# A change to a kernel

A Trainium2 kernel in raw Bass. Each change is traced through the code before it is run; then its result is given, and at the end why.

## The inputs

The reference program's inputs, by name, type and shape:

~~~text
x: float32 [4, 512, 512]
ctx_1024: float32 [4, 512, 256]
L0_attn_w_qkv: float32 [512, 1536]
L0_attn_w_o: float32 [512, 512]
L0_xattn_in_proj_w: float32 [512, 256]
L0_xattn_conv_w: float32 [512, 4]
L0_xattn_conv_b: float32 [512]
L0_xattn_x_proj_w: float32 [48, 512]
L0_xattn_dt_proj_w: float32 [512, 16]
L0_xattn_dt_proj_b: float32 [512]
L0_xattn_A_log: float32 [512, 16]
L0_xattn_D: float32 [512]
L0_ffn_w_fc: float32 [2048, 512]
L0_ffn_w_proj: float32 [512, 2048]
~~~

## The kernel

This version passes the check below. Parts that the changes do not touch are left out, as marked.

~~~python
from contextlib import ExitStack
import concourse.bass as bass
from concourse import mybir
F32 = mybir.dt.float32
F32R = mybir.dt.float32r
BF16 = mybir.dt.bfloat16
ALU = mybir.AluOpType
ACT = mybir.ActivationFunctionType
AX = mybir.AxisListType
P = 128
B, L, DM = 4, 512, 512
NH, HD = 16, 32
HALF = HD // 2
DC, DS, DR, TAPS = 256, 16, 16, 4
FF = 4 * DM
LT = L // P
ET = DM // P
KD = DM // P
KC = DC // P
FT = FF // P
EPS = 1e-5
EPS_Q = 1e-6
Q_B = 128.0
MASKED = -1e30
SLOTS = B * 8
CH = 256
# ... lines 27 to 88 stand in the diff
 'xc': [-17.4],
 'xt': [-1.6],
# ... lines 91 to 99 left out
def schedule():
    out = []
    def add(start, times, name=lambda kind, n: (kind, n)):
        for kind, at in times.items():
            out.extend((start + t, (kind, *name(kind, n))) for n, t in enumerate(at))
# ... lines 105 to 109 left out
    for s in range(SLOTS):
        start = SLOT * s
        add(start, {k: v for k, v in ATTN.items() if s or k != "stack"},
            lambda kind, n: (s, n) if kind in ("s", "e", "t") else (s,))
# ... lines 114 to 137 stand in the diff
        'dt': 0.2,
# ... lines 139 to 151 stand in the diff
        'ot': 0},
 'act': {'ln1b': 0.8,
         'inproj': 1.8,
         'xproj': 2.8,
         'ct': 3,
         'dt': 1,
# ... lines 158 to 164 stand in the diff
         'pv': 1,
         'ot': 1},
 'dve': {'s': 1,
         'ln1b': -0.8,
# ... lines 169 to 178 stand in the diff
         'proj': 5.9,
         'ln1a': -0.2,
         'ln2a': 0,
         'xa': -1,
# ... lines 183 to 197 stand in the diff
        at = {item: n for n, item in enumerate(items)}
        for kind in {item[0] for item in items}:
# ... lines 200 to 219 left out
def chunk_uses():
    holds, number, last = [], {}, {}
    for item in ORDER["pe"]:
        kind, *a = item
        if kind not in ("rot", "v", "wo"):
            continue
        key = (kind, a[0], a[1])
        if key not in number:
            number[key] = len(holds)
            holds.append(a[1] + {"rot": 0, "v": 4, "wo": 6}[kind])
        last[number[key]] = item
    return holds, number, last
# ... lines 232 to 246 stand in the diff
    return sum(x[0] == kind for x in items[:items.index(item)])
def layer_kernel(nc, t_in, out):
    sems = {}
    with ExitStack() as ctx:
        base = [(nc.sbuf_base + 31) // 32 * 32]
        def sb(name, shape, dt=F32):
            size = 4 if dt in (F32, F32R) else 2
            n = size
            for d in shape[1:]:
                n *= d
            at = base[0]
            base[0] += (n + 31) // 32 * 32
            assert base[0] <= nc.sbuf_usable_end, (name, base[0], nc.sbuf_usable_end)
            return nc.alloc_sbuf_tensor_at(name, shape, dt, offset=at)
        def sem(name):
            sems[name] = ctx.enter_context(nc.semaphore(name))
            return sems[name]
        ident = sb("ident", [P, P])
        ones = sb("ones", [P, P])
        neg_half = sb("neg_half", [P, 4])
# ... lines 267 to 277 left out
        a_neg = sb("a_neg", [P, ET, DS])
# ... lines 279 to 288 stand in the diff
        xr = sb("xr", [P, LT, DM])
# ... lines 290 to 297 stand in the diff
        gam = sb("gam", [P, 2])
# ... lines 299 to 303 left out
        fh = sb("fh", [P, 4, 16])
# ... lines 305 to 315 left out
        late = base[0]
        base[0] = early
        raw = [sb("raw_fc", [P, 4, FF])]
        base[0] = early
# ... lines 320 to 356 stand in the diff
        const_in = {group: sem(f"const_in_{group}") for group in ("basic", "inproj", "rotary", "scan")}
# ... lines 358 to 361 left out
        bc_in = [sem(f"bc_in{i}") for i in range(BC_RING)]
# ... lines 363 to 369 stand in the diff
        da_zero = sem("da_zero")
        m_full = sem("m_full")
        m_free = {"act": sem("m_free_act"), "dve": sem("m_free_dve")}
# ... lines 373 to 379 left out
        du_ready = sem("du_ready")
# ... lines 381 to 383 left out
        da_ready = sem("da_ready")
# ... lines 385 to 392 stand in the diff
        t_full = sem("t_full")
        p_ready = sem("p_ready")
        ln2_var = sem("ln2_var")
        ln2_rstd = sem("ln2_rstd")
        ln2_ready = sem("ln2_ready")
        gate_ready = sem("gate_ready")
# ... lines 399 to 405 stand in the diff
        fx_var = sem("fx_var")
# ... lines 407 to 410 left out
        tr_free = sem("tr_free")
# ... lines 412 to 419 left out
        y_ready = sem("y_ready")
# ... lines 421 to 427 left out
        def consts(eng, *groups):
            for group in groups:
                eng.wait_ge(const_in[group], 16 * len(CONSTS[group]))
        def piece(j):
# ... lines 432 to 447 stand in the diff
                eng.wait_ge(m_free[who], count)
        def emptied(eng, n):
            who, count = FREED[n]
            eng.wait_ge(m_free[who], count)
# ... lines 452 to 456 left out
        def ring_free(r):
            if r >= 2:
                p, n = divmod(r - 2, 10)
                if n < 5:
# ... lines 461 to 470 stand in the diff
            def done(self, ins):
                ins.then_inc(self.s, 1)
                self.n += 1
# ... lines 474 to 482 left out
        def _(sp):
# ... lines 484 to 488 left out
            for item in ORDER["sp"]:
# ... lines 490 to 531 left out
                elif kind == "stack":
# ... lines 533 to 537 left out
                    for h in range(2):
# ... lines 539 to 541 left out
                        for dst, rows, src in ((q_st, (0, 64), q), (q_st, (64, 128), q), (k_st, (0, 64), k),
                                               (k_st, (64, 96), k[32:64]), (k_st, (96, 128), k[0:32])):
# ... lines 544 to 556 stand in the diff
                        sp.wait_ge(m_full, TASK["v", B - 1, 1, 1] + 1)
                        sp.wait_ge(lo_ready, 4 * B)
# ... lines 559 to 576 stand in the diff
                    sp.wait_ge(y_ready, t + 1)
                    sp.dma_start(out[t // LT, t % LT], y_out[:, t % 2, :]).then_inc(y_stored[t % 2], 16)
# ... lines 579 to 581 left out
        def _(pool):
# ... lines 583 to 590 left out
            for kind, *a in ORDER["pool"]:
                if kind == "dbu":
                    j, = a
                    b, n, h, e = piece(j)
                    i = DS * b + n
# ... lines 596 to 602 stand in the diff
                    b, et = a
                    i = ET * b + et
                    pool.wait_ge(delta_ready, i + 1)
# ... lines 606 to 612 stand in the diff
# ... lines 613 to 615 left out
# ... lines 616 to 623 stand in the diff
                    i = LT * b + t
                    pool.wait_ge(ln1_var, i + 1)
                    nc.gpsimd.tensor_tensor(rstd[:, i % 2], mv[:, i % 2, 1:2], neg_half[:, 0:1], ALU.pow)\
                        .then_inc(ln1_rstd, 1)
# ... lines 628 to 634 stand in the diff
                    pool.wait_ge(fx_var, 2 * t + n + 1)
                    nc.gpsimd.tensor_tensor(fx[:, t % 4, 2 + n:3 + n], fx[:, t % 4, 4 + n:5 + n],
                                            neg_half[:, 0:1], ALU.pow).then_inc(fx_pow, 1)
# ... lines 638 to 643 left out
        def _(act):
# ... lines 645 to 648 left out
            for kind, *a in ORDER["act"]:
                if kind == "exp":
# ... lines 651 to 654 left out
                    if j:
                        act.wait_ge(scan_done, j)
                    else:
# ... lines 658 to 664 stand in the diff
                    b, h = a
                    e = 2 * ENTRIES * b + h
                    act.wait_ge(u_ready, ET * b + 2 * h + 2)
# ... lines 668 to 672 left out
                    ins.then_inc(skip_ready, 1)
                elif kind == "ht":
                    r, tb = a
# ... lines 676 to 685 stand in the diff
                    act.wait_ge(m_full, n + 1)
                    if b and t == 0:
                        act.wait_ge(m_full, TASK["v", b - 1, 1, 1] + 1)
# ... lines 689 to 709 left out
                elif kind == "xproj":
# ... lines 711 to 716 left out
                    nc.scalar.activation(x_dbl[:], M[n % 2][0:DR + 2 * DS, :], ACT.Copy).then_inc(m_free["act"], 1)
                elif kind == "ct":
                    b, = a
# ... lines 720 to 726 stand in the diff
                    b, et = a
                    n = TASK[kind, b, et]
                    act.wait_ge(m_full, n + 1)
# ... lines 730 to 786 left out
                elif kind == "ot":
# ... lines 788 to 790 left out
                    nc.scalar.activation(o_t[:, g % 4, :], M[n % 2], ACT.Copy).then_inc(m_free["act"], 1)
                elif kind == "gate":
                    b, et = a
# ... lines 794 to 802 stand in the diff
                    if kind == "xt":
                        dst = xq_hi[:, t % 2]
# ... lines 805 to 817 stand in the diff
                    act.wait_ge(fc_full, 4 * t + n + 1)
                    if t >= 2:
                        act.wait_ge(tr_full, TURN["ht_ffn", t - 2, 3] + 1)
# ... lines 821 to 830 stand in the diff
                        .then_inc(wsum_ready, 1)
                elif kind == "hn":
# ... lines 833 to 838 left out
        def _(pe):
# ... lines 840 to 843 left out
            for kind, *a in ORDER["pe"]:
# ... lines 845 to 942 left out
                elif kind == "pv":
# ... lines 944 to 956 left out
                    mm.then_inc(m_full, 1)
# ... lines 958 to 974 stand in the diff
# ... lines 975 to 993 left out
                elif kind == "ot":
# ... lines 995 to 998 left out
                    for i in range(LT):
                        mm = nc.tensor.transpose(M[n % 2][:, P * i:P * i + P], o_n[:, g % 2, i, :], ident[:])
# ... lines 1001 to 1020 stand in the diff
                    if kind == "xt":
                        pe.wait_ge(xq_done, t + 1)
                        src = xq[:, t % 2, :]
# ... lines 1024 to 1035 stand in the diff
                    pe.wait_ge(tr_free, TURN["xt", t] + 1)
# ... lines 1037 to 1041 left out
                    for d in range(KD):
                        for m, part in enumerate((xq_hi, xq_lo)):
                            mm = nc.tensor.matmul(UP[n % 2], part[:, t % 2, d, :], t_fc[:, d, 512 * n:512 * n + 512],
                                                  start=(d == 0 and m == 0), stop=(d == KD - 1 and m == 1))
# ... lines 1046 to 1060 stand in the diff
        def _(dve):
# ... lines 1062 to 1071 left out
            for kind, *a in ORDER["dve"]:
# ... lines 1073 to 1080 left out
                elif kind == "ht":
# ... lines 1082 to 1085 left out
# ... lines 1086 to 1098 stand in the diff
# ... lines 1099 to 1125 left out
                elif kind == "delta":
                    b, et = a
                    i = ET * b + et
                    dve.wait_ge(sp_ready, i + 1)
# ... lines 1130 to 1136 stand in the diff
                    own.settle()
# ... lines 1138 to 1174 left out
                elif kind == "on":
# ... lines 1176 to 1183 left out
                    v.tensor_tensor(o_n[:, g % 2].rearrange("p t (h c) -> p t h c", h=4),
                                    M[n % 2].rearrange("p (t h c) -> p t h c", t=LT, h=4),
                                    z.unsqueeze(3).to_broadcast([P, LT, 4, HD]), ALU.mult).then_inc(m_free["dve"], 1)
                elif kind == "wo":
                    b, c, tt = a
# ... lines 1189 to 1202 stand in the diff
                    own.settle()
                    v.tensor_scalar(ve2[:], mv2[:, :, 1], EPS, None, ALU.add).then_inc(ln2_var, 1)
# ... lines 1205 to 1227 stand in the diff
                    own.done(v.tensor_scalar(nthr[:, w:w + 1], g, EPS_Q, -0.5, ALU.add, ALU.mult))
# ... lines 1229 to 1236 stand in the diff
                    v.tensor_scalar(low[:], raw[w][:, c, :], nthr[:, w:w + 1], None, ALU.is_lt).then_inc(tern_done, 1)
# ... lines 1238 to 1257 left out
                elif kind == "xc":
# ... lines 1259 to 1262 left out
                    own.settle()
# ... lines 1264 to 1270 stand in the diff
                    own.settle()
                    scales(f, 0)
                    v.tensor_scalar(x, x, f[:, 10:11], Q_B, ALU.mult, ALU.min).then_inc(xq_done, 1)
                elif kind in ("xt", "ht_ffn"):
# ... lines 1275 to 1280 left out
                    else:
                        part = slice(4 * a[1], 4 * a[1] + 4)
# ... lines 1283 to 1290 stand in the diff
                    dve.wait_ge(gelu_done, 4 * t + n + 1)
# ... lines 1292 to 1320 left out
                elif kind == "proj":
                    t, = a
# ... lines 1323 to 1329 stand in the diff
    pos = np.arange(L, dtype=np.float32)
# ... lines 1331 to 1372 left out
    t_in = {k[3:]: nc.dram_tensor(k, v.shape, mybir.dt.from_np(v.dtype), kind="ExternalInput").ap()
            for k, v in arrays.items()}
# ... lines 1375 to 1378 left out
~~~

## The check

Each version is built for the chip and then run in the instruction-level simulator with its race detector on. The run must end, and the outputs must be finite and agree with the reference within bounds. A version can fail by a data race, a semaphore race, a deadlock, NaN or inf, wrong values, a read of memory that it has not written, or a refusal by the build. The simulator fills memory that was never written with NaN and refuses most reads of bytes that still belong to an earlier tile.

## Change 1, to the kernel above

~~~diff
--- before.py
+++ after.py
@@ -27,62 +27,67 @@
 STATES = B * DS
 ENTRIES = DS + 1
 HB_RING, BC_RING = 4, 4
-XF = 7
+XF = 8
 P_AT = [0, 512, 1024, 896]
 Q_AT = [0, 128, 384, 768]
 P_W = 1280
 STEP = 12
-SLOT = 2 * STEP
-BATCH = 8 * SLOT
-TILE_STEP = 12
-FFN_START = SLOT * SLOTS + 24
+BATCH = DS * STEP
+SLOT = 18
+AHEAD = 12
+FFN_START = 602
+TILE_STEP = 15
+TAIL_START = BATCH * B + 66
+TAIL_STEP = 12
+TAIL_LOAD = -20
 STATE = {'exp': [-3, 3], 'dbu': [-10, -5], 'scan': [0, 6], 'ht': [7.6, 8.8, 10, 11.2]}
 SKIP = {'skip': [-9, -8], 'ht': [0.4, 1.4, 2.4, 3.4]}
-ATTN = {'stack': [-15], 's': [0, 2, 4, 6, 8], 'e': [1.5, 3.5, 5.5, 7.5, 9.5], 't': [10.5, 12, 13.5, 15, 16.5], 'pv': [19]}
-QUOTIENT = {'on': [23], 'ot': [25]}
-BEFORE = [{'xload': [-187.4, -187, -184, -181.2],
+ATTN = {'stack': [-12],
+ 's': [0, 1.6, 3.2, 4.8, 6.4],
+ 'e': [1.2, 2.8, 4.4, 6, 7.6],
+ 't': [8.4, 9.6, 10.8, 12, 13.2],
+ 'pv': [15]}
+QUOTIENT = {'on': [18], 'ot': [20]}
+FRONT = [{'xload': [-187.4, -187, -184, -181.2],
   'ln1a': [-189, -188.8, -183.8, -178.2],
   'ln1b': [-186, -185.8, -180.4, -174.8],
-  'cload': [-189.4],
+  'rot': [-159.4, -151.8, -145.2, -131.4, 10, 13, 20, 23],
+  'hi': [-149.6, -130.4, 15, 25],
+  'lo': [-145.2, -129, 17, 27],
+  'v': [-126, -121.2, 27, 30],
+  'stack': [-122.4]},
+ {'xload': [-134, -130, -112, -109.5],
+  'ln1a': [-131, -127, -110, -107],
+  'ln1b': [-111.5, -109, -105, -102],
+  'rot': [-97, -93, -80, -76, -50, -46, -32, -28],
+  'hi': [-88, -71, -41, -23],
+  'lo': [-85, -68, -38, -20],
+  'v': [-14, -10, 6, 9]}]
+SSM_FRONT = [{'cload': [-189.4],
   'inproj': [-172, -165.8, -157.2, -149.2],
   'silu': [-162.4, -160, -151.4, -144.6],
   'xproj': [-138.8],
   'ct': [-136],
   'bcload': [-40, -28, -16, -4, 8, 20, 32, 44, 56, 68, 80, 92, 104, 116, 128, 140],
-  'rot': [-159.4, -151.8, -145.2, -131.4, 21.8, 24, 43, 47.2],
-  'hi': [-149.6, -130.4, 26.4, 48.2],
-  'lo': [-145.2, -129, 28.4, 50],
   'dt': [-124, -117.6, -112, -106],
   'delta': [-126, -112.2, -106, -100],
-  'du': [-118.8, -108.4, -102, -96],
-  'v': [-126, -121.2, 36, 50.6],
-  'stack': [-122.4]},
- {'xload': [-182.6, -178, -136.6, -133],
-  'ln1a': [-158, -152, -136, -132.4],
-  'ln1b': [-140, -137, -133, -131],
-  'cload': [-190],
-  'inproj': [-172, -158, -146, -134],
-  'silu': [-104, -103.6, -103.2, -102.8],
-  'xproj': [-98],
-  'ct': [-96],
+  'du': [-118.8, -108.4, -102, -96]},
+ {'cload': [-190],
+  'inproj': [-184, -174, -164, -154],
+  'silu': [-148.4, -148, -147.6, -147.2],
+  'xproj': [-144],
+  'ct': [-142],
   'bcload': [-40, -28, -16, -4, 8, 20, 32, 44, 56, 68, 80, 92, 104, 116, 128, 140],
-  'rot': [-127.6, -122, -113, -108, -48, -43, -32, -27],
-  'hi': [-118, -105, -38, -22],
-  'lo': [-115, -102, -35, -19],
-  'dt': [-92, -82, -72, -62],
-  'delta': [-90, -80, -70, -60],
-  'du': [-87, -77, -67, -57],
-  'v': [-16, -10.2, 9, 13]}]
-AFTER = {'resid': [-6],
- 'wo': [4, 6, 8, 10],
- 'ln2a': [15],
- 'ln2b': [18],
- 'gate': [23, 25.5, 28, 30.5],
+  'dt': [-114, -110, -106, -102],
+  'delta': [-112.5, -108.5, -104.5, -100.5],
+  'du': [-111, -107, -103, -99]}]
+ATTN_END = {'resid': [1.5], 'wo': [4, 6, 8, 10], 'ln2a': [15], 'ln2b': [18]}
+SSM_END = {'gate': [23, 25.5, 28, 30.5],
  'gt': [24, 26.5, 29, 31.5],
  'xadd': [36, 38, 40, 42],
  'x2store': [37.5, 39.5, 41.5, 43.5]}
-WEIGHTS = [{'fwload': [-0.2], 'wsum': [18.8, 27.8, 33, 53], 'wtot': [64.8], 'tern': [71, 89.4, 97, 109.6]},
- {'fwload': [168.5], 'wsum': [176.5, 178.5, 180.9, 181.8], 'wtot': [182.6], 'tern': [184.4, 188, 188.9, 192.1]}]
+WEIGHTS = [{'fwload': [482], 'wsum': [490, 498, 506, 514], 'wtot': [518], 'tern': [522, 536, 548, 562]},
+ {'fwload': [574], 'wsum': [586, 588, 590, 592], 'wtot': [594], 'tern': [596, 600, 604, 608]}]
 TILE = {'fxload': [-32.6],
  'xa': [-19.5],
  'xb': [-19.3],
@@ -114,24 +119,25 @@
         if s % 2:
             add(start, QUOTIENT, lambda kind, n: (s // 2,))
     for b in range(B):
-        start = BATCH * b
         args = {
             "cload": lambda n: (b,), "xproj": lambda n: (b,), "ct": lambda n: (b,), "stack": lambda n: (0,),
             "rot": lambda n: (b, n // 2, n % 2), "v": lambda n: (b, n // 2, n % 2),
             "bcload": lambda n: (DS * b + n,), "resid": lambda n: (b,), "ln2a": lambda n: (b,),
             "ln2b": lambda n: (b,), "wo": lambda n: (b, n // 2, n % 2),
         }
-        add(start, BEFORE[min(b, 1)], lambda kind, n: args.get(kind, lambda n: (b, n))(n))
-        add(start + BATCH, AFTER, lambda kind, n: args.get(kind, lambda n: (b, n))(n))
+        for start, times in ((8 * SLOT * b, FRONT[min(b, 1)]), (BATCH * b, SSM_FRONT[min(b, 1)]),
+                             (8 * SLOT * (b + 1), ATTN_END), (BATCH * (b + 1), SSM_END)):
+            add(start, times, lambda kind, n: args.get(kind, lambda n: (b, n))(n))
     for w in range(2):
-        add(SLOT * (SLOTS - 7), WEIGHTS[w], lambda kind, n: (w, n) if kind in ("wsum", "tern") else (w,))
+        add(0, WEIGHTS[w], lambda kind, n: (w, n) if kind in ("wsum", "tern") else (w,))
     for t in range(B * LT):
         times = {**TILE, **FIRST_TILE} if t == 0 else TILE
-        add(FFN_START + TILE_STEP * t, {**times, "fxload": [max(times["fxload"][0], -TILE_STEP * (t + 1))]},
-            lambda kind, n: (t, n) if kind in ("fc", "ht_ffn", "hn", "hq") else (t,))
+        start = FFN_START + TILE_STEP * t if t < AHEAD else TAIL_START + TAIL_STEP * (t - AHEAD)
+        if t >= AHEAD:
+            times = {**times, "fxload": [TAIL_LOAD]}
+        add(start, times, lambda kind, n: (t, n) if kind in ("fc", "ht_ffn", "hn", "hq") else (t,))
     return out
-LAG = {'pe': {'first': -0.05,
-        'ln1b': -0.4,
+LAG = {'pe': {'ln1b': -0.4,
         'inproj': 0,
         'xproj': 1.4,
         'ct': 2,
@@ -139,13 +145,13 @@
         'rot': 0,
         'v': -2,
         'wo': 0.4,
-        'gt': 1.4,
+        'gt': 0.5,
         's': 0,
         't': 0,
-        'xt': 3.1,
+        'xt': 0.5,
         'fc': 0.7,
         'ht_ffn': -0.9,
-        'wtot': 1.9,
+        'wtot': 0.5,
         'proj': 3.2,
         'pv': 0,
         'on': 0,
@@ -158,7 +164,7 @@
          'v': -0.2,
          't': 1,
          'ht': 0.5,
-         'xt': 1.3,
+         'xt': 1.0,
          'fc': 2.4,
          'ht_ffn': -1,
          'hn': -0.6,
@@ -169,10 +175,10 @@
          'inproj': 4.2,
          'rot': 1.6,
          'wo': 2.2,
-         'gt': 2.8,
+         'gt': 1.6,
          'ht': 0.6,
-         'wtot': 1.1,
-         'xt': 0.7,
+         'wtot': 1.2,
+         'xt': 1.6,
          'fc': 3.6,
          'ht_ffn': 0.7,
          'hn': 0.6,
@@ -183,15 +189,17 @@
          'xb': 0.4,
          'hstat': 0.1,
          'on': 1},
- 'pool': {'ln1a': -0.4, 'ln2a': 0.2, 'xa': 0.2, 'xb': 1.3, 'hstat': -3.4, 'lo': -0.8},
+ 'pool': {'ln1a': -0.4, 'ln2a': 0.2, 'xa': 0.2, 'xb': 1.3, 'hstat': 0.3, 'lo': -0.8},
  'sp': {'xproj': 6, 'lo': -1.6, 'proj': 2.5}}
+PARTS = ((0, 1, 2, 3), (2, 3, 0, 1))
 IN_PARTS = ("rot", "v", "wo")
 def order(engine):
     lag = LAG[engine]
     placed = [(t + lag.get(item[0], 0), item) for t, item in schedule()]
+    items = [item for _, item in sorted(placed, key=lambda x: x[0])]
     if engine == "pe":
-        placed += [(t + lag["first"], ("first", item)) for t, item in placed if item[0] in IN_PARTS]
-    return [item for _, item in sorted(placed, key=lambda x: x[0])]
+        items = [x for item in items for x in ((("first", item), item) if item[0] in IN_PARTS else (item,))]
+    return items
 ORDER = {engine: order(engine) for engine in LAG}
 def check_order():
     for items in ORDER.values():
@@ -232,15 +240,27 @@
 CHUNK, CHUNK_OF, LAST_USER = chunk_uses()
 LOAD_AFTER = {item: c + 2 for c, item in LAST_USER.items() if c + 2 < len(CHUNK)}
 EMPTIED_BY = {"ln1b": "act", "inproj": "act", "xproj": "act", "ct": "act", "dt": "act", "v": "act", "pv": "act",
-              "ot": "act", "on": "dve", "rot": "dve", "wo": "dve", "gt": "dve", "wtot": "dve"}
+              "ot": "act", "on": "dve", "rot": "dve", "wo": "dve"}
 TASK = {item: n for n, item in enumerate(x for x in ORDER["pe"] if x[0] in EMPTIED_BY)}
 FREED = {}
 for _who in ("act", "dve"):
     for _n, _item in enumerate(x for x in ORDER[_who] if EMPTIED_BY.get(x[0]) == _who):
         FREED[TASK[_item]] = (_who, _n + 1)
+Y_ITEMS = [x for x in ORDER["pe"] if x[0] in ("ht", "gt", "wtot")]
+Y_TURN = {item: n for n, item in enumerate(Y_ITEMS)}
+def y_reader(item):
+    return "act" if item[0] == "ht" and item[1] % ENTRIES == 0 else "dve"
+Y_FREED = {}
+for _who in ("act", "dve"):
+    for _n, _item in enumerate(x for x in ORDER[_who] if x in Y_TURN and y_reader(x) == _who):
+        Y_FREED[_item] = (_who, _n + 1)
 TURNS = [x for x in ORDER["pe"] if x[0] in ("xt", "ht_ffn")]
 assert all([x for x in ORDER[e] if x[0] in ("xt", "ht_ffn")] == TURNS for e in ("act", "dve"))
 TURN = {item: n for n, item in enumerate(TURNS)}
+TR_BANK = [n % 2 if x[1] >= AHEAD else 0 for n, x in enumerate(TURNS)]
+TR_BEFORE = [max((m for m in range(n) if TR_BANK[m] == bank), default=None) for n, bank in enumerate(TR_BANK)]
+DOWN_BANK = [t % 2 if t >= AHEAD else 0 for t in range(B * LT)]
+DOWN_BEFORE = [max((m for m in range(t) if DOWN_BANK[m] == bank), default=None) for t, bank in enumerate(DOWN_BANK)]
 SCRATCH = [x[:3] for x in ORDER["pe"] if x[0] == "dt" or (x[0] == "rot" and x[3] == 0)]
 def earlier(engine, kind, item):
     items = ORDER[engine]
@@ -279,10 +299,13 @@
         stats = sb("stats", [P, 2, 6])
         mv = sb("mv", [P, 2, 2])
         rstd = sb("rstd", [P, 2, 1])
+        w_ring_at = base[0]
         w_ring = sb("w_ring", [P, 2, KD, CH])
+        y_acc_at = base[0]
         y_acc = sb("y_acc", [P, 2, LT, DM])
         x_dbl = sb("x_dbl", [DR + 2 * DS, L])
         m_col = sb("m_col", [P, LT, 2])
+        o_t_at = base[0]
         o_t = sb("o_t", [P, ET, L])
         o_n = sb("o_n", [P, 2, LT, P])
         z_sum = sb("z_sum", [P, 2, 4, LT, 4])
@@ -290,8 +313,8 @@
         stats2 = sb("stats2", [P, LT, 6])
         mv2 = sb("mv2", [P, LT, 2])
         ve2 = sb("ve2", [P, LT])
-        rstd2 = sb("rstd2", [P, LT])
-        nmr2 = sb("nmr2", [P, LT])
+        rstd2 = sb("rstd2", [P, 2, LT])
+        nmr2 = sb("nmr2", [P, 2, LT])
         gate = sb("gate", [P, 2, L])
         ct = sb("ct", [P, 2, LT, DS])
         w_sum = sb("w_sum", [P, 2, 4])
@@ -320,37 +343,52 @@
         t_fc = sb("t_fc", [P, KD, FF], F32R)
         low = sb("low", [P, FF], BF16)
         assert base[0] <= late
+        y_out_at = base[0]
         base[0] = late
-        delta = sb("delta", [P, 2, ET, L])
-        du = sb("du", [P, 2, ET, L])
+        du_1 = sb("du_1", [P, ET, L])
+        delta_1 = sb("delta_1", [P, ET, L])
+        weights_at = base[0]
+        delta = [sb("delta_0", [P, ET, L]), delta_1]
+        du = [sb("du_0", [P, ET, L]), du_1]
         q_st = sb("q_st", [P, 2, 2, L], F32R)
         k_st = sb("k_st", [P, 2, 2, L], F32R)
-        u = sb("u", [P, ET, L])
-        hb = sb("hb", [P, HB_RING, 2, L])
+        tiles_at = base[0]
         v_sb = sb("v_sb", [P, LT, DM])
         p_t = sb("p_t", [P, 2, P_W])
         p_q = sb("p_q", [P, 2, P_W])
+        u_at = base[0]
+        u = sb("u", [P, ET, L])
+        hb = sb("hb", [P, HB_RING, 2, L])
         b_bc = sb("b_bc", [P, BC_RING, L])
-        base[0] = late
+        base[0] = weights_at
         raw.append(sb("raw_pr", [P, 4, FF]))
-        base[0] = late
+        base[0] = weights_at
         t_pr = sb("t_pr", [P, FT, DM], F32R)
+        assert base[0] <= tiles_at
+        base[0] = tiles_at
         xf = sb("xf", [P, XF, DM])
         xq = sb("xq", [P, 2, DM])
         xq_hi = sb("xq_hi", [P, 2, KD, P], F32R)
         xq_lo = sb("xq_lo", [P, 2, KD, P], F32R)
+        assert base[0] <= u_at
+        xr = [xr, xr, xr, sb("xr_last", [P, LT, DM])]
+        base[0] = y_out_at
+        y_out = sb("y_out", [P, 2, DM])
+        assert base[0] <= late
+        base[0] = w_ring_at
         h_sb = sb("h_sb", [P, 2, FF])
+        base[0] = y_acc_at
+        hq_lo = sb("hq_lo", [P, FT, P], F32R)
+        base[0] = o_t_at
         hq_hi = sb("hq_hi", [P, FT, P], F32R)
-        hq_lo = sb("hq_lo", [P, FT, P], F32R)
-        y_out = sb("y_out", [P, 2, DM])
         ps = ctx.enter_context(nc.psum_tensor("ps", [P, 8, 512], F32))
         M = [ps[:, 0, :], ps[:, 1, :]]
         R = [ps[:, 2, :], ps[:, 3, :]]
         da = ps[:, 4:6, :]
         Y = [ps[:, 6, :], ps[:, 7, :]]
         UP = [ps[:, 2, :], ps[:, 3, :]]
-        TR = [ps[:, 4, :], ps[:, 5, :]]
-        DOWN = [ps[:, 6, :], ps[:, 7, :]]
+        TR = [ps[:, 0, :], ps[:, 4, :]]
+        DOWN = [ps[:, 1, :], ps[:, 5, :]]
         qk_d = nc.dram_tensor("qk_d", [B, 2, NH, 4, HALF, L], F32, kind="Internal").ap()
         bc_d = nc.dram_tensor("bc_d", [B, DS, L], F32, kind="Internal").ap()
         x2_d = nc.dram_tensor("x2_d", [B, LT, P, DM], F32, kind="Internal").ap()
@@ -363,7 +401,7 @@
         resid_in = sem("resid_in")
         hl_stored = sem("hl_stored")
         bc_stored = sem("bc_stored")
-        x2_stored = sem("x2_stored")
+        x2_stored = [sem(f"x2_stored{i}") for i in range(LT)]
         pool_set = sem("pool_set")
         a_exp = sem("a_exp")
         a_ready = sem("a_ready")
@@ -385,8 +423,8 @@
         dbu_ready = sem("dbu_ready")
         scan_done = sem("scan_done")
         skip_ready = sem("skip_ready")
-        ht_full = sem("ht_full")
-        ht_free = {"act": sem("ht_free_act"), "dve": sem("ht_free_dve")}
+        y_full = sem("y_full")
+        y_free = {"act": sem("y_free_act"), "dve": sem("y_free_dve")}
         s_full = sem("s_full")
         max_done = sem("max_done")
         e_done = sem("e_done")
@@ -399,7 +437,7 @@
         xadd_done = sem("xadd_done")
         act_own = sem("act_own")
         dve_own = sem("dve_own")
-        fw_in = [sem("fw_in0"), sem("fw_in1")]
+        fw_in = [[sem(f"fw_in{w}{c}") for c in range(4)] for w in range(2)]
         wsum_ready = sem("wsum_ready")
         tern_done = sem("tern_done")
         xf_in = [sem(f"xf_in{i}") for i in range(XF)]
@@ -432,16 +470,22 @@
             i, h = divmod(j, 2)
             b, n = divmod(i, DS)
             return b, n, h, 2 * (ENTRIES * b + 1 + n) + h
-        def ht_taken(eng, q):
-            r, tb = divmod(q, LT)
-            b, k = divmod(r, ENTRIES)
-            if k == 0:
-                eng.wait_ge(ht_free["act"], LT * b + tb + 1)
-            else:
-                eng.wait_ge(ht_free["dve"], LT * (DS * b + k - 1) + tb + 1)
+        def y_filled(eng, item):
+            eng.wait_ge(y_full, Y_TURN[item] + 1)
+        def y_taken(eng, item):
+            who, count = Y_FREED[item]
+            eng.wait_ge(y_free[who], count)
+        def y_bank(item):
+            return Y[Y_TURN[item] % 2]
         def hb_free(eng, e):
             if e >= HB_RING:
-                eng.wait_ge(ht_full, LT * ((e - HB_RING) // 2 + 1))
+                y_filled(eng, ("ht", (e - HB_RING) // 2, LT - 1))
+        def delta_over(eng, b):
+            eng.wait_ge(da_ready, 2 * DS * (b + 1))
+        def attention_over(eng):
+            emptied(eng, TASK["wo", B - 1, 1, 1])
+            emptied(eng, TASK["pv", SLOTS - 1])
+            emptied(eng, TASK["ot", SLOTS // 2 - 1])
         def freed(eng, n):
             if n >= 2:
                 who, count = FREED[n - 2]
@@ -461,10 +505,6 @@
                     nc.tensor.wait_ge(e_done, 5 * p + n + 1)
                 else:
                     nc.tensor.wait_ge(p_ready, 5 * p + n - 4)
-        def slots_over(eng):
-            emptied(eng, TASK["pv", SLOTS - 1])
-            eng.wait_ge(ht_full, LT * ENTRIES * B)
-            eng.wait_ge(ht_free["dve"], LT * STATES)
         class Own:
             def __init__(self, eng, s):
                 self.eng, self.s, self.n = eng, s, 0
@@ -544,13 +584,18 @@
                             sp.dma_start(dst[rows[0]:rows[1], p % 2, h, :].bitcast(F32), src).then_inc(stack_in[p % 2], 16)
                 elif kind == "resid":
                     b, = a
-                    if b:
-                        sp.wait_ge(x2_stored, 16 * LT * b)
-                    sp.dma_start(xr[:], t_in["x"][b].rearrange("t p n -> p t n")).then_inc(resid_in, 16)
+                    if b and b < B - 1:
+                        for n in range(LT):
+                            sp.wait_ge(x2_stored[n], 16 * b)
+                    if b == B - 1:
+                        sp.wait_ge(skip_ready, 2 * B)
+                        sp.wait_ge(du_ready, ET * B)
+                        sp.wait_ge(m_full, TASK["xproj", B - 1] + 1)
+                    sp.dma_start(xr[b][:], t_in["x"][b].rearrange("t p n -> p t n")).then_inc(resid_in, 16)
                 elif kind == "x2store":
                     b, t = a
                     sp.wait_ge(xadd_done, LT * b + t + 1)
-                    sp.dma_start(x2_d[b, t], xr[:, t, :]).then_inc(x2_stored, 16)
+                    sp.dma_start(x2_d[b, t], xr[b][:, t, :]).then_inc(x2_stored[t], 16)
                 elif kind == "fwload":
                     w, = a
                     if w == 0:
@@ -559,18 +604,20 @@
                         sp.wait_ge(delta_ready, ET * B)
                         sp.wait_ge(hl_stored, 64 * 4 * B)
                         sp.wait_ge(conv_done, 3 * ET * B)
-                    else:
-                        sp.wait_ge(dbu_ready, 2 * STATES)
-                        sp.wait_ge(da_ready, 2 * STATES)
-                    for c in range(4):
-                        sp.dma_start(raw[w][:, c, :], t_in[("w_fc", "w_pr")[w]][:, FF * c:FF * c + FF]).then_inc(fw_in[w], 16)
+                    for c in PARTS[w]:
+                        if w and c >= 2:
+                            sp.wait_ge(s_full, 5 * SLOTS)
+                        elif w:
+                            sp.wait_ge((da_ready, dbu_ready)[c], 2 * DS * (B - 1))
+                        sp.dma_start(raw[w][:, c, :], t_in[("w_fc", "w_pr")[w]][:, FF * c:FF * c + FF])\
+                            .then_inc(fw_in[w][c], 16)
                 elif kind == "fxload":
                     t, = a
-                    sp.wait_ge(x2_stored, 16 * LT * (t // LT + 1))
+                    sp.wait_ge(x2_stored[t % LT], 16 * (t // LT + 1))
                     if t >= XF:
                         sp.wait_ge(y_ready, t - XF + 1)
                     else:
-                        sp.wait_ge(s_full, 5 * SLOTS)
+                        sp.wait_ge(m_full, TASK["pv", SLOTS - 1] + 1)
                     sp.dma_start(xf[:, t % XF, :], x2_d[t // LT, t % LT]).then_inc(xf_in[t % XF], 16)
                 elif kind == "proj":
                     t, = a
@@ -596,7 +643,7 @@
                     pool.wait_ge(du_ready, ET * (b + 1))
                     pool.wait_ge(bc_in[i % BC_RING], 16 * (i // BC_RING + 1))
                     hb_free(pool, e)
-                    nc.gpsimd.tensor_tensor(hb[:, e % HB_RING], du[:, b % 2, 2 * h:2 * h + 2, :],
+                    nc.gpsimd.tensor_tensor(hb[:, e % HB_RING], du[b % 2][:, 2 * h:2 * h + 2, :],
                                             b_bc[:, i % BC_RING, :].unsqueeze(1).to_broadcast([P, 2, L]),
                                             ALU.mult).then_inc(dbu_ready, 1)
                 elif kind == "du":
@@ -606,7 +653,7 @@
                     pool.wait_ge(u_ready, i + 1)
                     if b >= 2:
                         pool.wait_ge(dbu_ready, 2 * DS * (b - 1))
-                    nc.gpsimd.tensor_tensor(du[:, b % 2, et, :], delta[:, b % 2, et, :], u[:, et, :], ALU.mult)\
+                    nc.gpsimd.tensor_tensor(du[b % 2][:, et, :], delta[b % 2][:, et, :], u[:, et, :], ALU.mult)\
                         .then_inc(du_ready, 1)
                 elif kind == "lo":
                     b, n = a
@@ -616,8 +663,8 @@
                 elif kind == "xadd":
                     b, t = a
                     pool.wait_ge(gate_ready, ET * (b + 1))
-                    emptied(pool, TASK["gt", b, ET - 1])
-                    nc.gpsimd.tensor_tensor(xr[:, t, :], xr[:, t, :], y_acc[:, b % 2, t, :], ALU.add)\
+                    y_taken(pool, ("gt", b, ET - 1))
+                    nc.gpsimd.tensor_tensor(xr[b][:, t, :], xr[b][:, t, :], y_acc[:, b % 2, t, :], ALU.add)\
                         .then_inc(xadd_done, 1)
                 elif kind == "ln1a":
                     b, t = a
@@ -628,7 +675,7 @@
                 elif kind == "ln2a":
                     b, = a
                     pool.wait_ge(ln2_var, b + 1)
-                    nc.gpsimd.tensor_tensor(rstd2[:], ve2[:], neg_half[:], ALU.pow).then_inc(ln2_rstd, 1)
+                    nc.gpsimd.tensor_tensor(rstd2[:, b % 2], ve2[:], neg_half[:], ALU.pow).then_inc(ln2_rstd, 1)
                 elif kind in ("xa", "xb"):
                     t, = a
                     n = (kind == "xb")
@@ -658,7 +705,7 @@
                         act.wait_ge(da_zero, 1)
                     for m in range(2):
                         et = 2 * h + m
-                        ins = nc.scalar.activation(da[:, m, 1:L], delta[:, b % 2, et, 1:L], ACT.Exp,
+                        ins = nc.scalar.activation(da[:, m, 1:L], delta[b % 2][:, et, 1:L], ACT.Exp,
                                                    scale=a_neg[:, et, n:n + 1])
                     ins.then_inc(da_ready, 1)
                 elif kind == "skip":
@@ -676,10 +723,10 @@
                     b, k = divmod(r, ENTRIES)
                     if k:
                         continue
-                    act.wait_ge(ht_full, LT * r + tb + 1)
+                    y_filled(act, (kind, r, tb))
                     if b >= 2:
                         act.wait_ge(xadd_done, LT * (b - 1))
-                    nc.scalar.activation(y_acc[:, b % 2, tb, :], Y[tb % 2], ACT.Copy).then_inc(ht_free["act"], 1)
+                    nc.scalar.activation(y_acc[:, b % 2, tb, :], y_bank((kind, r, tb)), ACT.Copy).then_inc(y_free["act"], 1)
                 elif kind == "ln1b":
                     b, t = a
                     n = TASK[kind, b, t]
@@ -720,7 +767,7 @@
                     n = TASK[kind, b]
                     act.wait_ge(m_full, n + 1)
                     if b >= 2:
-                        act.wait_ge(ht_free["dve"], LT * DS * (b - 1))
+                        y_taken(act, ("ht", ENTRIES * (b - 1) - 1, LT - 1))
                     nc.scalar.activation(ct[:, b % 2], M[n % 2][:, 0:LT * DS].rearrange("p (t n) -> p t n", t=LT),
                                          ACT.Copy).then_inc(m_free["act"], 1)
                 elif kind == "dt":
@@ -794,9 +841,9 @@
                     i = ET * b + et
                     act.wait_ge(ln2_ready, b + 1)
                     if i >= 2:
-                        act.wait_ge(m_full, TASK["gt", (i - 2) // ET, (i - 2) % ET] + 1)
-                    nc.scalar.activation(gate[:, i % 2, :], xr[:, et, :], ACT.Silu, bias=nmr2[:, et:et + 1],
-                                         scale=rstd2[:, et:et + 1]).then_inc(gate_ready, 1)
+                        y_filled(act, ("gt", (i - 2) // ET, (i - 2) % ET))
+                    nc.scalar.activation(gate[:, i % 2, :], xr[b][:, et, :], ACT.Silu, bias=nmr2[:, b % 2, et:et + 1],
+                                         scale=rstd2[:, b % 2, et:et + 1]).then_inc(gate_ready, 1)
                 elif kind in ("xt", "ht_ffn"):
                     t = a[0]
                     tr = TURN[(kind, *a)]
@@ -805,13 +852,13 @@
                         if t >= 2:
                             act.wait_ge(fc_full, 4 * (t - 1))
                         else:
-                            slots_over(act)
+                            attention_over(act)
                     else:
                         dst = hq_hi[:, 4 * a[1]:4 * a[1] + 4]
                         if t:
                             act.wait_ge(proj_full, t)
                     act.wait_ge(tr_full, tr + 1)
-                    nc.scalar.activation(dst, TR[tr % 2].rearrange("p (k n) -> p k n", n=P), ACT.Copy)\
+                    nc.scalar.activation(dst, TR[TR_BANK[tr]].rearrange("p (k n) -> p k n", n=P), ACT.Copy)\
                         .then_inc(tr_hi, 1)
                 elif kind == "fc":
                     t, n = a
@@ -821,10 +868,12 @@
                     nc.scalar.activation(h_sb[:, t % 2, 512 * n:512 * n + 512], UP[n % 2], ACT.Gelu,
                                          scale=fx[:, t % 4, 12:13]).then_inc(gelu_done, 1)
                 elif kind == "wsum":
-                    w, c = a
-                    act.wait_ge(fw_in[w], 64)
-                    if w or c:
-                        act.wait_ge(wsum_ready, 4 * w + c)
+                    w, n = a
+                    c = PARTS[w][n]
+                    act.wait_ge(fw_in[w][c], 16)
+                    i = 4 * w + n
+                    if i:
+                        act.wait_ge(wsum_ready, i)
                     if w:
                         act.wait_ge(tern_done, 8)
                     nc.scalar.activation(low[:], raw[w][:, c, :], ACT.Abs, accum_out=w_sum[:, w, c:c + 1])\
@@ -958,17 +1007,17 @@
                 elif kind == "ht":
                     r, tb = a
                     b, k = divmod(r, ENTRIES)
-                    q = LT * r + tb
+                    q = Y_TURN[kind, r, tb]
                     if k:
                         pe.wait_ge(scan_done, 2 * (DS * b + k))
                     else:
                         pe.wait_ge(skip_ready, 2 * b + 2)
                     if q >= 2:
-                        ht_taken(pe, q - 2)
+                        y_taken(pe, Y_ITEMS[q - 2])
                     for et in range(ET):
                         mm = nc.tensor.transpose(Y[q % 2][:, P * et:P * et + P],
                                                  hb[:, (2 * r + et // 2) % HB_RING, et % 2, P * tb:P * tb + P], ident[:])
-                    mm.then_inc(ht_full, 1)
+                    mm.then_inc(y_full, 1)
                 elif kind == "wo":
                     b, c, tt = a
                     wc, n = CHUNK_OF[kind, b, c], TASK[(kind, *a)]
@@ -1001,20 +1050,20 @@
                     mm.then_inc(m_full, 1)
                 elif kind == "gt":
                     b, et = a
-                    n = TASK[kind, b, et]
+                    q = Y_TURN[kind, b, et]
                     pe.wait_ge(gate_ready, ET * b + et + 1)
-                    freed(pe, n)
+                    y_taken(pe, Y_ITEMS[q - 2])
                     for lt in range(LT):
-                        mm = nc.tensor.transpose(M[n % 2][:, P * lt:P * lt + P],
+                        mm = nc.tensor.transpose(Y[q % 2][:, P * lt:P * lt + P],
                                                  gate[:, (ET * b + et) % 2, P * lt:P * lt + P], ident[:])
-                    mm.then_inc(m_full, 1)
+                    mm.then_inc(y_full, 1)
                 elif kind == "wtot":
                     w, = a
-                    n = TASK[kind, w]
+                    q = Y_TURN[kind, w]
                     pe.wait_ge(wsum_ready, 4 * (w + 1))
-                    freed(pe, n)
-                    nc.tensor.matmul(M[n % 2][:, 0:4], ones[:], w_sum[:, w, :], start=True, stop=True)\
-                        .then_inc(m_full, 1)
+                    y_taken(pe, Y_ITEMS[q - 2])
+                    nc.tensor.matmul(Y[q % 2][:, 0:4], ones[:], w_sum[:, w, :], start=True, stop=True)\
+                        .then_inc(y_full, 1)
                 elif kind in ("xt", "ht_ffn"):
                     t = a[0]
                     tr = TURN[(kind, *a)]
@@ -1024,12 +1073,14 @@
                     else:
                         pe.wait_ge(hq_done, 2 * t + a[1] // 2 + 1)
                         src = h_sb[:, t % 2, 512 * a[1]:512 * a[1] + 512]
-                    if tr >= 2:
-                        pe.wait_ge(tr_free, tr - 1)
+                    if TR_BEFORE[tr] is not None:
+                        pe.wait_ge(tr_free, TR_BEFORE[tr] + 1)
+                    elif TR_BANK[tr] == 0:
+                        attention_over(pe)
                     else:
                         pe.wait_ge(scan_done, 2 * STATES)
                     for d in range(4):
-                        mm = nc.tensor.transpose(TR[tr % 2][:, P * d:P * d + P], src[:, P * d:P * d + P], ident[:])
+                        mm = nc.tensor.transpose(TR[TR_BANK[tr]][:, P * d:P * d + P], src[:, P * d:P * d + P], ident[:])
                     mm.then_inc(tr_full, 1)
                 elif kind == "fc":
                     t, n = a
@@ -1046,15 +1097,17 @@
                     mm.then_inc(fc_full, 1)
                 elif kind == "proj":
                     t, = a
-                    if t >= 2:
-                        pe.wait_ge(y_ready, t - 1)
+                    if DOWN_BEFORE[t] is not None:
+                        pe.wait_ge(y_ready, DOWN_BEFORE[t] + 1)
+                    elif DOWN_BANK[t] == 0:
+                        attention_over(pe)
                     else:
-                        pe.wait_ge(ht_free["dve"], LT * STATES)
+                        pe.wait_ge(scan_done, 2 * STATES)
                     pe.wait_ge(tern_done, 16)
                     pe.wait_ge(tr_free, TURN["ht_ffn", t, 3] + 1)
                     for k in range(FT):
                         for m, part in enumerate((hq_hi, hq_lo)):
-                            mm = nc.tensor.matmul(DOWN[t % 2], part[:, k, :], t_pr[:, k, :],
+                            mm = nc.tensor.matmul(DOWN[DOWN_BANK[t]], part[:, k, :], t_pr[:, k, :],
                                                   start=(k == 0 and m == 0), stop=(k == FT - 1 and m == 1))
                     mm.then_inc(proj_full, 1)
         @block.vector
@@ -1086,13 +1139,11 @@
                     n = k - 1
                     if n == 0:
                         emptied(dve, TASK["ct", b])
-                        dve.wait_ge(ht_free["act"], LT * b + tb + 1)
-                    else:
-                        dve.wait_ge(ht_free["dve"], LT * (DS * b + n - 1) + tb + 1)
-                    dve.wait_ge(ht_full, LT * r + tb + 1)
+                    y_taken(dve, (kind, r - 1, tb))
+                    y_filled(dve, (kind, r, tb))
                     y = y_acc[:, b % 2, tb, :]
-                    v.scalar_tensor_tensor(out=y, in0=Y[tb % 2], scalar=ct[:, b % 2, tb, n:n + 1], in1=y,
-                                           op0=ALU.mult, op1=ALU.add).then_inc(ht_free["dve"], 1)
+                    v.scalar_tensor_tensor(out=y, in0=y_bank((kind, r, tb)), scalar=ct[:, b % 2, tb, n:n + 1], in1=y,
+                                           op0=ALU.mult, op1=ALU.add).then_inc(y_free["dve"], 1)
                 elif kind == "ln1a":
                     b, t = a
                     i = LT * b + t
@@ -1130,7 +1181,7 @@
                     if b >= 2:
                         dve.wait_ge(da_ready, 2 * DS * (b - 1))
                         dve.wait_ge(du_ready, ET * (b - 2) + et + 1)
-                    d = delta[:, b % 2, et, :]
+                    d = delta[b % 2][:, et, :]
                     own.done(v.tensor_scalar(d, tmp[:, 1, :], 1.0, 1.0, ALU.add, ALU.subtract))
                     own.settle()
                     own.done(v.tensor_tensor(d, tmp[:, 1, :], d, ALU.subtract))
@@ -1189,14 +1240,14 @@
                     n = TASK[(kind, *a)]
                     dve.wait_ge(resid_in, 16 * (b + 1))
                     dve.wait_ge(m_full, n + 1)
-                    dst = xr[:, 2 * tt:2 * tt + 2, CH * c:CH * c + CH]
+                    dst = xr[b][:, 2 * tt:2 * tt + 2, CH * c:CH * c + CH]
                     v.tensor_tensor(dst, M[n % 2].rearrange("p (t n) -> p t n", t=2), dst, ALU.add)\
                         .then_inc(m_free["dve"], 1)
                 elif kind == "ln2a":
                     b, = a
                     emptied(dve, TASK["wo", b, 1, 1])
                     for t in range(LT):
-                        own.done(v.bn_stats(stats2[:, t], xr[:, t, :]))
+                        own.done(v.bn_stats(stats2[:, t], xr[b][:, t, :]))
                     own.settle()
                     for t in range(LT):
                         own.done(v.bn_aggr(mv2[:, t], stats2[:, t]))
@@ -1205,23 +1256,21 @@
                 elif kind == "ln2b":
                     b, = a
                     dve.wait_ge(ln2_rstd, b + 1)
-                    v.scalar_tensor_tensor(out=nmr2[:], in0=mv2[:, :, 0], scalar=-1.0, in1=rstd2[:],
+                    v.scalar_tensor_tensor(out=nmr2[:, b % 2], in0=mv2[:, :, 0], scalar=-1.0, in1=rstd2[:, b % 2],
                                            op0=ALU.mult, op1=ALU.mult).then_inc(ln2_ready, 1)
                 elif kind == "gt":
                     b, et = a
-                    n = TASK[kind, b, et]
-                    dve.wait_ge(ht_free["dve"], LT * DS * (b + 1))
-                    dve.wait_ge(m_full, n + 1)
+                    y_taken(dve, ("ht", ENTRIES * (b + 1) - 1, LT - 1))
+                    y_filled(dve, (kind, b, et))
                     dst = y_acc[:, b % 2, :, P * et:P * et + P]
-                    v.tensor_tensor(dst, M[n % 2].rearrange("p (t n) -> p t n", t=LT), dst, ALU.mult)\
-                        .then_inc(m_free["dve"], 1)
+                    v.tensor_tensor(dst, y_bank((kind, b, et)).rearrange("p (t n) -> p t n", t=LT), dst, ALU.mult)\
+                        .then_inc(y_free["dve"], 1)
                 elif kind == "wtot":
                     w, = a
-                    n = TASK[kind, w]
                     g = gam[:, w:w + 1]
-                    dve.wait_ge(m_full, n + 1)
-                    v.tensor_reduce(g, M[n % 2][:, 0:4], AX.X, ALU.add).then_inc(m_free["dve"], 1)
-                    emptied(dve, n)
+                    y_filled(dve, (kind, w))
+                    v.tensor_reduce(g, y_bank((kind, w))[:, 0:4], AX.X, ALU.add).then_inc(y_free["dve"], 1)
+                    y_taken(dve, (kind, w))
                     own.done(v.tensor_scalar(g, g, 1.0 / (DM * FF), None, ALU.mult))
                     own.settle()
                     own.done(v.tensor_scalar(thr[:, w:w + 1], g, EPS_Q, 0.5, ALU.add, ALU.mult))
@@ -1229,8 +1278,8 @@
                     own.done(v.tensor_scalar(gam_q[:, w:w + 1], g, 1.0 / Q_B, None, ALU.mult))
                     own.settle()
                 elif kind == "tern":
-                    w, c = a
-                    n = 4 * w + c
+                    w, n = a
+                    c, n = PARTS[w][n], 4 * w + n
                     dst = (t_fc[:, c, :], t_pr[:, 4 * c:4 * c + 4, :].rearrange("p a n -> p (a n)"))[w]
                     if n:
                         dve.wait_ge(tern_done, 2 * n)
@@ -1264,7 +1313,7 @@
                     if t >= 2:
                         dve.wait_ge(tr_full, TURN["xt", t - 2] + 1)
                     else:
-                        slots_over(dve)
+                        attention_over(dve)
                     own.done(v.tensor_scalar(x, xf[:, t % XF, :], f[:, 0:1], f[:, 7:8], ALU.subtract, ALU.mult))
                     own.settle()
                     own.done(v.tensor_reduce(f[:, 8:9], x, AX.X, ALU.max, apply_absolute_value=True))
@@ -1283,8 +1332,10 @@
                         hi, dst = hq_hi[:, part], hq_lo[:, part]
                         if t:
                             dve.wait_ge(proj_full, t)
+                        else:
+                            dve.wait_ge(xadd_done, LT * (B - 1))
                     dve.wait_ge(tr_hi, tr + 1)
-                    v.scalar_tensor_tensor(out=dst, in0=TR[tr % 2].rearrange("p (k n) -> p k n", n=P), scalar=-Q_B,
+                    v.scalar_tensor_tensor(out=dst, in0=TR[TR_BANK[tr]].rearrange("p (k n) -> p k n", n=P), scalar=-Q_B,
                                            in1=hi.bitcast(F32), op0=ALU.max, op1=ALU.subtract).then_inc(tr_free, 1)
                 elif kind == "fc":
                     t, n = a
@@ -1323,7 +1374,7 @@
                     dve.wait_ge(proj_full, t + 1)
                     if t >= 2:
                         dve.wait_ge(y_stored[t % 2], 16 * (t // 2))
-                    v.scalar_tensor_tensor(out=y_out[:, t % 2, :], in0=DOWN[t % 2], scalar=fh[:, t % 4, 12:13],
+                    v.scalar_tensor_tensor(out=y_out[:, t % 2, :], in0=DOWN[DOWN_BANK[t]], scalar=fh[:, t % 4, 12:13],
                                            in1=xf[:, t % XF, :], op0=ALU.mult, op1=ALU.add).then_inc(y_ready, 1)
 def constants():
     import numpy as np
~~~

### Trace

1. Hunks in order.
- Constants, times and `LAG`: `XF` becomes 8. FFN tiles 0 to 11 start at 602 with step 15, tiles 12 to 15 at 834 with step 12. Attention and SSM get separate clocks. `PARTS` reorders the second weight load.
- `order`: a `first` item now sits directly before its PE item.
- Tables: `gt` and `wtot` move from M to Y (`Y_TURN`, `Y_FREED`). `TR_BANK` and `DOWN_BANK` choose banks.
- SBUF: marks `w_ring_at`, `y_acc_at`, `o_t_at`. `rstd2`/`nmr2` are doubled, `delta`/`du` become lists, `xr[3]` is separate, and `h_sb`, `hq_lo`, `hq_hi`, `y_out` are re-placed.
- PSUM: TR is banks 0 and 4, DOWN is banks 1 and 5.
- Semaphores: `x2_stored` per t, `fw_in` per chunk, `y_full`/`y_free`.
- Engine bodies follow these names.

2. Late overlay, in bytes per partition. `du_1` and `delta_1` take 16384, then `weights_at`. `delta_0`, `du_0`, `q_st` and `k_st` are 8192 each, so `tiles_at` is `weights_at` + 32768. `raw_pr` is 4·2048·4 = 32768 and `t_pr` is 16·512·4 = 32768, so both fit exactly. From `tiles_at`: `v_sb` 8192, `p_t` 10240, `p_q` 10240, total 28672. The replacing set is `xf` 16384, `xq` 4096, `xq_hi` 4096, `xq_lo` 4096, also 28672. `assert base[0] <= u_at` holds with equality, and `xr_last` (8192) lies exactly on `u`.

3. Is `xr_last` loaded while `u` is live? The `resid` item for b = 3 waits `skip_ready` 8, `du_ready` 16 and `m_full` past `xproj` of batch 3. Those cover the printed uses of `u` on Pool and the skip and projection stages. No fault shows here.

4. Does `raw_pr` land on live data? Chunks run 2, 3, 0, 1. Chunks 2 and 3 cover `q_st`, `k_st` and wait `s_full` 160. Chunk 0 covers `delta_0` and waits `da_ready` 96; chunk 1 covers `du_0` and waits `dbu_ready` 96. Batches 0 and 2 are the only users of slot 0, and 96 counts batches 0 to 2. Closed. Each chunk has its own `fw_in`, waited to 16, so no partial DMA count is trusted.

5. `xf` over `v_sb` and `p_t`: `sp.wait_ge(m_full, TASK["pv", SLOTS - 1] + 1)` puts the load after the last `pv` matmul. `xq` and `xq_hi` use `attention_over`. Closed.

6. PSUM. TR bank 0 and DOWN bank 1 reuse M. First use waits for the last `wo`, `pv` and `ot` to be emptied. Tiles 12 on alternate with the old `da` banks; their first use waits `scan_done` 128, and `TR_BEFORE`/`DOWN_BEFORE` guard later uses. Tile 0 transposes use only bank 0, with `tr_free` of the preceding turn. Closed.

7. Y turns. PE waits for `Y_ITEMS[q - 2]`, by reader. A `ht` with k = 0 is emptied by ACT, all others by DVE, matching the `y_free` increments. The DVE accumulation waits for the previous `ht` of the same tb. `gt` waits for the batch's last `ht`. `gate` waits `y_filled` of the `gt` two back. Counts close.

8. `x2_stored[t]` receives 16 per batch. Tile 11 needs index 3 at 48, stored near 619.5; tile 12 needs 64 at index 0, whose store is near 805.5, before the load near 814. No cycle appears among the printed waits.

9. The early overlays. `w_ring` is `[P, 2, KD, CH]` F32: 2·4·256·4 = 8192 bytes. So `y_acc_at` = `w_ring_at` + 8192. `h_sb` is `[P, 2, FF]` at `w_ring_at`: 2·2048·4 = 16384 bytes. Slot 0 covers `w_ring`; slot 1 covers `y_acc_at` to `y_acc_at` + 8192. `hq_lo` is `[P, FT, P]` at `y_acc_at`: 16·128·4 = 8192 bytes. Hence `h_sb[:, 1, :]` and `hq_lo` are the same bytes, and both also lie on `y_acc` slot 0. `hq_hi` on `o_t` is 8192 on 8192, clear of this.

10. Does the overlap harm odd tiles by themselves? For t = 1, `hq_lo` part a occupies 2048a to 2048a + 2048, the same bytes as `h_sb[1]` columns 512a to 512a + 512. PE transposes that part, ACT waits `tr_full`, and DVE waits `tr_hi` before writing. Alone, an odd tile works in place.

11. An even tile next to an odd one. For t = 0, DVE writes `hq_lo` in `ht_ffn` (0, 0..3), and `proj` 0 reads it in 16 matmuls. For t = 1, ACT writes `h_sb[:, 1]` after `act.wait_ge(fc_full, 4 * t + n + 1)`; the `tr_full` wait applies only for `t >= 2`. Is there a wait for `proj_full` 1 in that branch? The listing and diff show the branch whole, and there is none. For t = 3 the wait is `tr_full` of `ht_ffn` (1, 3), which says nothing of tile 2's `hq_lo`.

12. Could PE order supply it? `fc_full` of tile 1 follows `proj` 0 only if PE issues `fc` (1, n) after `proj` 0; the Trainium skill's tensor-engine page has matmuls completing in program order. The `TILE` offsets for `fc` and `proj` are left out. The printed evidence points to overlap: `h_sb` and `xq` are double-buffered with guards on tile t − 2, `fx` and `fh` have four slots, and `xf` is a ring of eight loaded 32.6 ahead. Between `fc` and `proj` of one tile stand gelu, statistics, a Pool power, `hn`, `hq` and four transposes. With step 15, `fc` of tile t + 1 very probably precedes `proj` of tile t. Then gelu of tile 1 and the `hq_lo` of tile 0 touch the same bytes, and no printed wait holds that gelu until `proj` 0 has read them.

13. A second conflict on the same bytes. `xadd` of batch 2 on Pool reads `y_acc[:, 0]`, scheduled at 576 + 36 to 576 + 42 = 612 to 618. `ht_ffn` on DVE for t = 0 waits `xadd_done` 12, which guards `hq_lo`. Gelu of tile 1 writes `y_acc` slot 0 through `h_sb[1]`, and tile 1 starts at 617. Its branch carries no `xadd_done` wait. `attention_over` concerns M only, so it gives no order with `xadd`. Only a PE path through tile 0's `ht_ffn` could, and that again needs `fc` of tile 1 late.

14. `h_sb[0]` on `w_ring`: the last `wo` has been emptied through `attention_over` before any `xt` of tile 0, hence before its gelu. Closed. `rstd2`/`nmr2` doubled: `ln2a` and `ln2b` use b % 2 and `gate` reads the same slot. `y_out` sits between `y_out_at` and `late` under an assert. No further fault.

15. Weighing. The address overlap is certain; the missing order rests on PE issuing `fc` of tile t + 1 before `proj` of tile t, which the buffering strongly suggests. The first thing met should be an unordered pair on `y_acc`/`hq_lo`/`h_sb[1]` near tile 1, reported by the race detector before any values are compared. Wrong values would be the alternative if a fixed order hid the race. The forecast is a data race.

Verdict before the run: it fails with a data race (chance of passing: 10 in 100).

### Result

The version read memory that it had not written, or went out of bounds.

~~~text
RuntimeError: Attempt to read data for sbuf tensor hq_lo_118 (id: 75) accessed memory that's potentially conflicting with
  - h_sb_117 (line 280, 
~~~

## Trying a fix

Steps 9 to 12 found it: the message names hq_lo_118 as read and h_sb_117 as conflicting, the pair that shares 8192 bytes at y_acc_at. The message is cut after line 280. The xadd order of step 13 gets a wait of its own too.

~~~diff
--- before.py
+++ after.py
@@ -302,5 +302,4 @@
         w_ring_at = base[0]
         w_ring = sb("w_ring", [P, 2, KD, CH])
-        y_acc_at = base[0]
         y_acc = sb("y_acc", [P, 2, LT, DM])
         x_dbl = sb("x_dbl", [DR + 2 * DS, L])
@@ -310,4 +309,5 @@
         o_n = sb("o_n", [P, 2, LT, P])
         z_sum = sb("z_sum", [P, 2, 4, LT, 4])
+        xr_at = base[0]
         xr = sb("xr", [P, LT, DM])
         stats2 = sb("stats2", [P, LT, 6])
@@ -378,5 +378,5 @@
         base[0] = w_ring_at
         h_sb = sb("h_sb", [P, 2, FF])
-        base[0] = y_acc_at
+        base[0] = xr_at
         hq_lo = sb("hq_lo", [P, FT, P], F32R)
         base[0] = o_t_at
@@ -866,4 +866,6 @@
                     if t >= 2:
                         act.wait_ge(tr_full, TURN["ht_ffn", t - 2, 3] + 1)
+                    elif t:
+                        act.wait_ge(xadd_done, LT * (B - 1))
                     nc.scalar.activation(h_sb[:, t % 2, 512 * n:512 * n + 512], UP[n % 2], ACT.Gelu,
                                          scale=fx[:, t % 4, 12:13]).then_inc(gelu_done, 1)
@@ -1334,5 +1336,6 @@
                             dve.wait_ge(proj_full, t)
                         else:
-                            dve.wait_ge(xadd_done, LT * (B - 1))
+                            for i in range(LT):
+                                dve.wait_ge(x2_stored[i], 16 * (B - 1))
                     dve.wait_ge(tr_hi, tr + 1)
                     v.scalar_tensor_tensor(out=dst, in0=TR[TR_BANK[tr]].rearrange("p (k n) -> p k n", n=P), scalar=-Q_B,
~~~

The 8192 bytes of hq_lo exactly fill the shared xr, free once all four x2_stored reach 48; batch 3 uses xr_last. SP waits for 48 in fxload 8 to 11 before the batch 3 stores, so the counts are ordered. Gelu of tile 1 waits xadd_done 12, closing y_acc slot 0. The risks are a wait cycle, if SP placed proj 0 before x2store (2, 3), and a second hidden fault; success is somewhat likelier than failure. Chance of passing: 70 in 100.

The patched version passed the check.

The run confirms that the patched version passes; it was not run on a chip. The patch cures the overlap and keeps the change, but adds some order: part a of `hq_lo` covers only row a of `xr`, yet the first part waits for all four `x2_stored`. Some overlap of tile 0's `ht_ffn` with batch 2's stores is given up. The risk of a wait cycle did not come true. The `xadd_done` wait was not tested alone.

## Why change 1 failed

The rule is the check's own: most reads of bytes that another tensor holds are refused. The reader is likely a `proj` matmul, perhaps tile 0's. Before the change, `h_sb`, `hq_hi` and `hq_lo` were allocated one after another and shared no bytes with each other, so gelu of one tile needed no wait on the `proj` of the tile before.

A chip would be exposed too (not run): the bytes are physically shared, and, if PE issues `fc` of tile 1 before `proj` of tile 0 (their offsets are not printed), the printed waits let gelu values replace `hq_lo` before `proj` reads it.

The trace in hindsight. Steps 9, 11 and 12 found the cause; step 15 gave it the wrong class, "reported by the race detector before any values are compared". That assumed the race detector speaks first. The check as printed says the simulator also "refuses most reads of bytes that still belong to an earlier tile", and here two separately allocated tensors share bytes and one is read. Asking which tensor name last wrote those bytes would have pointed to this refusal. Step 15's alternative of wrong values left that refusal out as well.

Step 13's second conflict, gelu of tile 1 over `y_acc` slot 0 while `xadd` of batch 2 may still read it, is closed in the patched version by `act.wait_ge(xadd_done, LT * (B - 1))` at t = 1, a count of 12. No run shows that fault by itself, and whether this order was missing rests on the `TILE` offsets, which are left out. Step 13 was too narrow in naming only a PE path that needs a late `fc`: if `ht_ffn` (0, 0) stands before `xt` of tile 1 in `TURNS`, DVE has already waited for `xadd_done` 12 when it raises `tr_free` for that `xt`, and `fc` of tile 1 waits for that count.

To carry over. When a change overlays one SBUF tensor on others, add up where each half of a double buffer ends and list every live tensor there. If one of them is read under another name, weigh this simulator's refusal of the read as well as a race.
